# A change to a kernel

A Trainium2 kernel in Tile for eight cores. Each change is traced through the code before it is run; then its result is given, and at the end why.

## The inputs

From the reference program:

~~~python
kernel_name = 'mk_sandwich_d1_jaxref_r8_c51f67'
~~~

The reference program's inputs, by name, type and shape, before any split over the cores:

~~~text
L0_attn_hidden_states: bfloat16 [1, 1024, 256]
L0_attn_q_a_w: bfloat16 [192, 256]
L0_attn_q_a_ln_w: bfloat16 [192]
L0_attn_q_b_w: bfloat16 [3072, 192]
L0_attn_kv_a_w: bfloat16 [1088, 256]
L0_attn_kv_a_ln_w: bfloat16 [64]
L0_attn_kv_b_w: bfloat16 [4096, 64]
L0_attn_o_w: bfloat16 [256, 2048]
L0_attn_sp_q_w: bfloat16 [256, 256]
L0_attn_sp_k_w: bfloat16 [256, 256]
L0_attn_sp_v_w: bfloat16 [256, 256]
L0_attn_sp_o_w: bfloat16 [256, 256]
L0_attn_gate_w: bfloat16 [2, 256]
L0_attn_gate_b: bfloat16 [2]
L0_ffn_up_kernel: bfloat16 [256, 1024]
L0_ffn_up_bias: bfloat16 [1024]
L0_ffn_down_kernel: bfloat16 [1024, 256]
L0_ffn_down_bias: bfloat16 [256]
~~~

## The kernel

This version passes the check below.

~~~python
import numpy as np
import ml_dtypes
from concourse import bass, mybir
BF = mybir.dt.bfloat16
F32 = mybir.dt.float32
I32 = mybir.dt.int32
ACT = mybir.ActivationFunctionType
OP = mybir.AluOpType
AX = mybir.AxisListType
ROWS = ("core_a", "core_b", "hbm")
GROUPS = [list(range(8))]
SC_MAIN = 192.0 ** -0.5
SC_PAT = 0.25
L_MIN, L_MAX = 1e-25, 1e25
def input_shard_spec():
    return {
        "L0_attn_hidden_states": (None, ROWS, None),
        "L0_attn_q_b_w": (ROWS, None),
        "L0_attn_kv_b_w": (ROWS, None),
        "L0_attn_o_w": (None, ROWS),
        "L0_attn_sp_q_w": (ROWS, None),
        "L0_attn_sp_k_w": (ROWS, None),
        "L0_attn_sp_v_w": (ROWS, None),
        "L0_ffn_up_kernel": (None, ROWS),
        "L0_ffn_down_kernel": (ROWS, None),
    }
def _rope_tables():
    inv = 1.0 / 10000.0 ** (np.arange(0, 64, 2, dtype=np.float32) / 64)
    ang = np.outer(inv, np.arange(1024, dtype=np.float32)).astype(np.float32)
    ang = np.tile(ang, (4, 1)).reshape(128, 2, 512)
    sign = np.where(np.arange(128) % 64 < 32, -1.0, 1.0)[:, None, None]
    return np.stack([np.cos(ang), sign * np.sin(ang)], 2).astype(ml_dtypes.bfloat16)
def kernel(tc, ins, outs):
    nc = tc.nc
    rope_d = nc.inline_tensor(_rope_tables(), name="rope_tab")
    pid = nc.sync.partition_id()
    with (
        tc.sbuf_pool(name="sb", bufs=1) as sb,
        tc.sbuf_pool(name="pp", bufs=6) as pp,
        tc.sbuf_pool(name="fb", bufs=2) as fb,
        tc.psum_pool(name="ps", bufs=3) as ps,
        tc.psum_pool(name="pb", bufs=1) as pb,
        tc.psum_pool(name="pa", bufs=1) as pa,
        tc.manual_schedule(),
    ):
        _body(tc, nc, ins, outs[0], rope_d, pid, sb, pp, fb, ps, pb, pa)
def _body(tc, nc, ins, out_d, rope_d, pid, sb, pp, fb, ps, pb, pa):
    def s_tile(shape=(128, 2, 512), dt=F32):
        return ps.tile(list(shape), dt, name="s", tag="s")
    def a_tile(shape, dt):
        return pa.tile(shape, dt, name="a", tag="a")
    def b_tile(shape=(128, 512), dt=F32):
        return pb.tile(list(shape), dt, name="b", tag="b")
    def T(shape, dt, name):
        return sb.tile(shape, dt, name=name)
    qa = ins["L0_attn_q_a_w"]
    kva = ins["L0_attn_kv_a_w"]
    qb = ins["L0_attn_q_b_w"]
    x = T([128, 256], BF, "x")
    w1 = T([128, 256], BF, "w1")
    w2 = T([128, 256], BF, "w2")
    w3 = T([128, 256], BF, "w3")
    w4 = T([128, 256], BF, "w4")
    qbn = T([128, 2, 192], BF, "qbn")
    qbp = T([128, 192], BF, "qbp")
    kvb = T([128, 4, 64], BF, "kvb")
    lnq = T([128, 2], BF, "lnq")
    lnk = T([128, 1], BF, "lnk")
    gb = T([128, 2], BF, "gb")
    rope = T([128, 2, 2, 512], BF, "rope")
    wq = T([128, 512], BF, "wq")
    ow = T([128, 2, 256], BF, "ow")
    spo = T([128, 2, 256], BF, "spo")
    ubias = T([1, 1024], BF, "ubias")
    dbias = T([1, 256], BF, "dbias")
    nc.scalar.preload_act_table_set("abs_reciprocal_sqrt_and_small")
    nc.sync.dma_start(out=x[:], in_=ins["L0_attn_hidden_states"][0, :, :])
    nc.scalar.dma_start(out=w3[34:66, :], in_=ins["L0_attn_sp_q_w"][:, :])
    nc.sync.dma_start(out=w1[:], in_=qa[0:128, :])
    nc.sync.dma_start(out=w2[0:64, :], in_=qa[128:192, :])
    nc.scalar.dma_start(out=w3[66:98, :], in_=ins["L0_attn_sp_k_w"][:, :])
    nc.scalar.dma_start(out=qbn[:], in_=qb[:, :].rearrange("(h r) c -> r h c", h=2)[0:128])
    nc.sync.dma_start(out=kvb[:], in_=ins["L0_attn_kv_b_w"][:, :].rearrange("(g d) c -> d g c", g=4))
    qln = ins["L0_attn_q_a_ln_w"]
    kln = ins["L0_attn_kv_a_ln_w"]
    for hh in range(2):
        nc.sync.dma_start(out=qbp[64 * hh:64 * hh + 64, :], in_=qb[192 * hh + 128:192 * hh + 192, :])
    nc.sync.dma_start(out=gb[:], in_=ins["L0_attn_gate_b"][:].unsqueeze(0).broadcast_to([128, 2]))
    nc.sync.dma_start(out=lnk[0:64, :], in_=kln[:].unsqueeze(1))
    nc.sync.dma_start(out=lnk[64:128, :], in_=kln[:].unsqueeze(1))
    nc.sync.dma_start(out=w4[:], in_=kva[bass.ds(pid * 128 + 64, 128), :])
    nc.sync.dma_start(out=rope[:], in_=rope_d[:, :, :, :])
    idt = T([128, 128], BF, "idt")
    ident = idt[:]
    nc.gpsimd.memset(ident, 0.0)
    nc.gpsimd.affine_select(out=ident, in_=ident, compare_op=OP.not_equal, fill=1.0, base=0,
                            pattern=[[-1, 128]], channel_multiplier=1)
    nc.gpsimd.dma_start(out=w2[64:128, :], in_=kva[0:64, :])
    nc.gpsimd.dma_start(out=w3[2:34, :], in_=ins["L0_attn_sp_v_w"][:, :])
    nc.gpsimd.dma_start(out=w3[0:2, :], in_=ins["L0_attn_gate_w"][:, :])
    nc.gpsimd.dma_start(out=lnq[0:64, 1:2], in_=qln[128:192].unsqueeze(1))
    nc.gpsimd.dma_start(out=lnq[:, 0:1], in_=qln[0:128].unsqueeze(1))
    zt = T([128, 512], BF, "zt")
    nc.vector.memset(zt[:], 0.0)
    def warm(t, k, n=256):
        for _ in range(k):
            nc.tensor.matmul(t, lhsT=zt[:, 0:128], rhs=zt[:, 0:n], start=True, stop=True, skip_group_check=True)
    ones = T([1, 128], BF, "ones")
    eps5 = T([128, 1], F32, "eps5")
    eps6 = T([128, 1], F32, "eps6")
    vown = T([128, 72], BF, "vown")
    PQ = T([128, 1024], BF, "PQ")
    PK = T([128, 1024], BF, "PK")
    wTp = T([128, 2, 256], BF, "wTp")
    pv = T([128, 8, 2, 17], BF, "pv")
    nc.vector.memset(eps5[:], 1e-5)
    nc.vector.memset(eps6[:], 1e-6)
    nc.vector.memset(ones[:], 1.0)
    nc.vector.memset(wTp[:], 0.0)
    nc.vector.memset(pv[:, :, :, 16:17], 1.0)
    onesb = T([128, 1], BF, "onesb")
    nc.vector.memset(onesb[:], 1.0)
    nc.vector.memset(vown[:, 64:72], 0.0)
    nc.vector.memset(vown[:, 64:66], 1.0)
    hT_all = T([128, 8, 2, 128], BF, "hT_all")
    hqT_all = T([128, 8, 2, 128], BF, "hqT_all")
    V = T([128, 8, 72], BF, "V")
    K0 = T([128, 8, 128], BF, "K0")
    K1 = T([128, 8, 128], BF, "K1")
    wovd = T([128, 8, 2, 256], BF, "wovd")
    upq_all = T([128, 8, 2, 128], BF, "upq_all")
    dnq_all = T([128, 8, 256], BF, "dnq_all")
    rc0 = T([128, 8, 64], BF, "rc0")
    rc1 = T([128, 8, 64], BF, "rc1")
    rcp = T([128, 8, 32], BF, "rcp")
    fl_all = T([128, 8, 16], BF, "fl_all")
    res_all = T([128, 8, 256], BF, "res_all")
    cc_ctx = tc.collective(replica_groups=GROUPS, shared_outs=[hT_all[:], hqT_all[:], V[:], K0[64:128], K1[0:64],
                           wovd[:], upq_all[:], dnq_all[:], rc0[:], rc1[:], rcp[:], res_all[:], fl_all[:]], sems=13)
    with cc_ctx as cc:
        sems = list(cc.sems)
        def send(dst, src, pat, sem, rearr=False):
            kw = {"rearrange" if rearr else "repeat": pat}
            return cc.remote_dma_broadcast_einops(dst, src, remote_sem=sem, **kw)
        def stats(src, name):
            st = T([128, 6], F32, name + "st")
            mv = T([128, 2], F32, name + "mv")
            rs = T([128, 1], F32, name + "rs")
            nc.vector.bn_stats(out=st[:], in_=src)
            nc.vector.bn_aggr(out=mv[:], in_=st[:])
            nc.scalar.activation(out=rs[:], in_=mv[:, 1:2], func=ACT.Abs_reciprocal_sqrt, bias=eps5[:])
            nc.scalar.preload_act_table_set("natural_log_exp_and_others")
            return mv, rs
        mv, rs = stats(x[:], "l0")
        h = T([128, 256], BF, "h")
        for c in range(2):
            cs = slice(128 * c, 128 * c + 128)
            nc.vector.tensor_scalar(out=h[:, cs], in0=x[:, cs], scalar1=mv[:, 0:1], scalar2=rs[:], op0=OP.subtract, op1=OP.mult)
        wT = T([128, 2, 354], BF, "wT")
        tw = b_tile((128, 2, 512), BF)
        dz = s_tile()
        m1 = s_tile()
        warm(dz[:, 0, :], 6, 512)
        for c in range(2):
            nc.tensor.transpose(tw[:, c, 0:128], w1[:, 128 * c:128 * c + 128], ident)
        hT = T([128, 2, 128], BF, "hT")
        ht_ps = a_tile([128, 128], BF)
        nc.tensor.transpose(ht_ps[:], h[:, 0:128], ident)
        nc.tensor.matmul(dz[:, 1, 0:128], lhsT=h[:, 128:256], rhs=ident, start=True, stop=True)
        nc.vector.tensor_copy(hT[:, 0, :], ht_ps[:])
        nc.vector.tensor_copy(hT[:, 1, :], dz[:, 1, 0:128])
        tw3 = a_tile([128, 2, 98], BF)
        for c in range(2):
            nc.tensor.transpose(tw3[:, c, :], w3[0:98, 128 * c:128 * c + 128], ident[0:98, 0:98])
        for c in range(2):
            nc.tensor.transpose(tw[:, c, 128:256], w2[:, 128 * c:128 * c + 128], ident)
        i0 = [send(hT_all[:, :, c, :], hT[:, c, :], "R p n -> S p R n", sems[12 * c]) for c in range(2)]
        lnqf = T([128, 1], F32, "lnqf")
        nc.scalar.copy(wT[:, :, 256:290], tw3[:, :, 0:34])
        wv = wTp[:].rearrange("p c (k r h d) -> p c k r h d", k=2, r=2, h=2)
        for k in range(2):
            for r in range(2):
                nc.scalar.copy(wv[:, :, k, r, :, 0:16], tw3[:, :, 34 + 32 * k:66 + 32 * k].rearrange("p c (h d) -> p c h d", h=2))
        nc.vector.tensor_copy(wT[:, :, 0:256], tw[:, :, 0:256])
        nc.vector.tensor_copy(lnqf[:], lnq[:, 0:1])
        nat = a_tile([128, 512], F32)
        warm(dz[:, 0, :], 2, 512)
        for c in range(2):
            nc.tensor.matmul(nat[:, 0:258], lhsT=hT[:, c, :], rhs=wT[:, c, 0:258], start=(c == 0), stop=(c == 1))
        for c, n in ((0, 128), (1, 64)):
            cs = slice(128 * c, 128 * c + n)
            for col, wd, l, r in ((0, 64, qbp[:, cs], ident[:, 0:64]), (64, 64, qbn[:, 0, cs], kvb[:, 0, :]),
                                  (128, 64, qbn[:, 1, cs], kvb[:, 2, :]), (192, 64, qbp[:, cs], ident[:, 64:128])):
                nc.tensor.matmul(m1[0:n, c, col:col + wd], lhsT=l, rhs=r, start=(col == 0), stop=True, skip_group_check=True)
        mw = T([128, 2, 256], BF, "mw")
        nc.vector.memset(mw[64:128, 1, :], 0.0)
        nc.vector.tensor_scalar(out=mw[:, 0, :], in0=m1[:, 0, 0:256], scalar1=lnqf[:], scalar2=None, op0=OP.mult)
        nc.vector.tensor_scalar(out=mw[0:64, 1, :], in0=m1[0:64, 1, 0:256], scalar1=lnq[0:64, 1:2], scalar2=None, op0=OP.mult)
        ss = T([128, 2], F32, "ss")
        junk = T([128, 192], BF, "junk")
        rr = T([128, 2], F32, "rr")
        gt = T([128, 6], F32, "gt")
        nc.scalar.activation(out=junk[:], in_=nat[:, 0:192], func=ACT.Square, scale=192.0 ** -0.5, accum_out=ss[:, 0:1])
        nc.scalar.activation(out=junk[:, 0:64], in_=nat[:, 192:256], func=ACT.Square, scale=0.125, accum_out=ss[:, 1:2])
        nc.scalar.activation(out=rr[:], in_=ss[:], func=ACT.Ln, bias=eps6[:])
        nc.scalar.activation(out=rr[:], in_=rr[:], func=ACT.Exp, scale=-0.5)
        def proj(dst, wtile, cols, src, g):
            for c in range(2):
                nc.tensor.matmul(dst, lhsT=wtile[:, c, cols], rhs=src[:, 4 * g:4 * g + 4, c, :], start=(c == 0), stop=(c == 1))
        def half(g):
            return slice(512 * g, 512 * g + 512)
        pqt = s_tile()[:, 0, :]
        pkt = s_tile()[:, 0, :]
        for c in range(2):
            cc.wait_inc(sems[12 * c], i0[c], acquire=[hT_all[:, :, c, :]])
            for q, t in enumerate((pqt, pkt)):
                nc.tensor.matmul(t, lhsT=wTp[:, c, 128 * q:128 * q + 128], rhs=hT_all[:, 0:4, c, :], start=(c == 0), stop=(c == 1))
        nc.scalar.copy(PQ[:, half(0)], pqt)
        hq = T([128, 256], BF, "hq")
        hqT = T([128, 2, 128], BF, "hqT")
        cT = T([128, 128], BF, "cT")
        cdup = T([128, 2, 64], BF, "cdup")
        nc.vector.tensor_scalar(out=hq[:], in0=h[:], scalar1=rr[:, 0:1], scalar2=None, op0=OP.mult)
        nc.vector.tensor_copy(PK[:, 0:256], pkt[:, 0:256])
        nc.vector.tensor_scalar(out=cdup[:], in0=nat[:, 192:256].unsqueeze(1).broadcast_to([128, 2, 64]), scalar1=rr[:, 1:2],
                                scalar2=None, op0=OP.mult)
        nc.vector.tensor_tensor(out=gt[:, 0:2], in0=nat[:, 256:258], in1=gb[:], op=OP.add)
        nc.vector.tensor_copy(PK[:, 256:512], pkt[:, 256:512])
        Wq = T([128, 2, 256], BF, "Wq")
        m2 = b_tile((128, 2, 256), F32)
        for f in range(2):
            for c, ww in enumerate((w1, w2)):
                nc.tensor.matmul(m2[:, f, :], lhsT=ww[:, 128 * f:128 * f + 128], rhs=mw[:, c, :], start=(f == 0 and c == 0),
                                 stop=(c == 1), skip_group_check=True)
        Q0 = T([128, 1024], BF, "Q0")
        Q1 = T([128, 1024], BF, "Q1")
        owT = T([128, 2, 256], BF, "owT")
        spoT = T([128, 2, 256], BF, "spoT")
        G = T([128, 8, 2], F32, "G")
        ctx = T([128, 2, 8, 64], BF, "ctx")
        ctp = T([128, 8, 32], BF, "ctp")
        wk = T([128, 2, 128], BF, "wk")
        RA = {}
        def bg_hq():
            hqct = a_tile([128, 3, 128], BF)
            for c in range(2):
                nc.tensor.transpose(hqct[:, c, :], hq[:, 128 * c:128 * c + 128], ident)
            nc.tensor.transpose(hqct[:, 2, :], cdup[:].rearrange("p a b -> p (a b)"), ident)
            nc.vector.tensor_copy(hqT[:], hqct[:, 0:2, :])
            RA["i1"] = send(hqT_all[:], hqT[:], "R p c n -> S p R c n", sems[1])
            nc.vector.tensor_scalar(out=cT[:], in0=hqct[:, 2, :], scalar1=lnk[:], scalar2=None, op0=OP.mult)
            i = send(K0[64:128], cT[64:128, :], "R p n -> S p R n", sems[2])
            i += send(K1[0:64], cT[0:64, :], "R p n -> S p R n", sems[2])
            RA["i2"] = i
        def bg_pk1():
            t = s_tile()
            proj(t[:, 0, :], wTp, slice(128, 256), hT_all, 1)
            for c in range(2):
                nc.tensor.matmul(t[:, 1, 128 * c:128 * c + 128], lhsT=w4[:, 128 * c:128 * c + 128], rhs=ident, start=(c == 0),
                                 stop=True, skip_group_check=True)
            nc.vector.tensor_copy(PK[:, half(1)], t[:, 0, :])
            bg_Wq()
            nc.vector.tensor_copy(wk[:], t[:, 1, 0:256].rearrange("p (c n) -> p c n", c=2))
        def bg_Wq():
            nc.vector.tensor_copy(Wq[:], m2[:])
        def bg_pq1():
            t = b_tile()
            proj(t[:], wTp, slice(0, 128), hT_all, 1)
            nc.vector.tensor_copy(PQ[:, half(1)], t[:])
        def bg_pv():
            pvt = a_tile([128, 8, 2, 16], F32)
            for r in range(8):
                for c in range(2):
                    nc.tensor.matmul(pvt[:, r], lhsT=hT_all[:, r, c, :], rhs=wT[:, c, 258:290], start=(r == 0 and c == 0),
                                     stop=(c == 1), skip_group_check=True)
            nc.vector.tensor_copy(pv[:, :, :, 0:16], pvt[:])
        def rot_load(dst, src, p0, n):
            for a in range(p0, p0 + n, 64):
                nc.sync.dma_start(out=dst[a:a + 32, :], in_=src[a + 32:a + 64, :])
                (nc.gpsimd if n > 64 else nc.sync).dma_start(out=dst[a + 32:a + 64, :], in_=src[a:a + 32, :])
        def bg_k(g):
            t = b_tile()
            proj(t[:], wk, slice(0, 128), hT_all, g)
            ra, rb = RA["k", g] = T([128, 512], BF, f"rak{g}"), T([128, 512], BF, f"rbk{g}")
            nc.vector.tensor_copy(ra[:], t[:])
            rot_load(rb, ra, 0, 128)
        def fin_k(g, part):
            ra, rb = RA["k", g]
            if part == 0:
                nc.gpsimd.tensor_tensor(out=ra[:], in0=ra[:], in1=rope[:, g, 0, :], op=OP.mult)
                nc.gpsimd.tensor_tensor(out=rb[:], in0=rb[:], in1=rope[:, g, 1, :], op=OP.mult)
                return
            for b, K in enumerate((K0, K1)):
                rs_ = slice(64 * b, 64 * b + 64)
                nc.vector.tensor_tensor(out=K[rs_, 4 * g:4 * g + 4, :].rearrange("p a b -> p (a b)"), in0=ra[rs_, :], in1=rb[rs_, :],
                                        op=OP.add)
        QB = (Q0, Q1)
        def bg_q(g, j):
            t = b_tile()
            proj(t[:], Wq, slice(128 * j, 128 * j + 128), hqT_all, g)
            if j == 0:
                RA["q", g] = T([128, 512], BF, f"rbq{g}")
            nc.vector.tensor_copy(QB[j][:, half(g)], t[:])
            rot_load(RA["q", g], QB[j][:, half(g)], 64 * j, 64)
        def fin_q(g, part):
            rb = RA["q", g]
            eng = nc.gpsimd if part else nc.vector
            Q = QB[part]
            rs_ = slice(64 * part, 64 * part + 64)
            eng.tensor_tensor(out=rb[rs_, :], in0=rb[rs_, :], in1=rope[rs_, g, 1, :], op=OP.mult)
            eng.tensor_tensor(out=Q[rs_, half(g)], in0=Q[rs_, half(g)], in1=rope[rs_, g, 0, :], op=OP.mult)
            eng.tensor_tensor(out=Q[rs_, half(g)], in0=Q[rs_, half(g)], in1=rb[rs_, :], op=OP.add)
        def bg_gate():
            nc.vector.tensor_copy(vown[:, 0:64], cdup[:, 0, :])
            nc.vector.tensor_tensor(out=gt[:, 2:3], in0=gt[:, 1:2], in1=gt[:, 0:1], op=OP.subtract)
            nc.vector.tensor_tensor(out=gt[:, 3:4], in0=gt[:, 0:1], in1=gt[:, 1:2], op=OP.subtract)
            nc.scalar.activation(out=gt[:, 2:4], in_=gt[:, 2:4], func=ACT.Exp)
        xc = T([128, 256], F32, "xc")
        vxe = T([128, 1], F32, "vxe")
        def bg_gate2():
            nc.gpsimd.tensor_scalar(out=vxe[:], in0=mv[:, 1:2], scalar1=1e-5, scalar2=None, op0=OP.add)
            nc.gpsimd.tensor_scalar(out=xc[:], in0=x[:], scalar1=mv[:, 0:1], scalar2=None, op0=OP.subtract)
            nc.vector.tensor_scalar(out=gt[:, 2:4], in0=gt[:, 2:4], scalar1=1.0, scalar2=None, op0=OP.add)
            nc.vector.reciprocal(gt[:, 0:2], gt[:, 2:4])
            nc.vector.tensor_copy(vown[:, 66:68], gt[:, 0:2])
            nc.vector.tensor_tensor(out=vown[:, 68:70], in0=gt[:, 0:2], in1=vown[:, 66:68], op=OP.subtract)
        def bg_bgloads():
            nc.sync.dma_start(out=wq[:, 0:256].rearrange("p (c n) -> p c n", c=2),
                              in_=ins["L0_ffn_up_kernel"][:, :].rearrange("(c p) n -> p c n", p=128))
            nc.sync.dma_start(out=wq[:, 256:512], in_=ins["L0_ffn_down_kernel"][:, :])
            nc.sync.dma_start(out=ow[:], in_=ins["L0_attn_o_w"][:, :].rearrange("(c p) n -> p c n", p=128))
            nc.sync.dma_start(out=spo[:], in_=ins["L0_attn_sp_o_w"][:, :].rearrange("(c p) n -> p c n", p=128))
            nc.sync.dma_start(out=ubias[:], in_=ins["L0_ffn_up_bias"][:].unsqueeze(0))
            nc.sync.dma_start(out=dbias[:], in_=ins["L0_ffn_down_bias"][:].unsqueeze(0))
        def bg_owT(src, dst):
            t = a_tile([128, 2, 256], BF)
            for c in range(2):
                for d in range(2):
                    nc.tensor.transpose(t[:, d, 128 * c:128 * c + 128], src[:, c, 128 * d:128 * d + 128], ident)
            nc.vector.tensor_copy(dst[:], t[:])
        wov = T([128, 2, 256], BF, "wov")
        wsum = T([128, 2, 2], F32, "wsum")
        def centre(w, k):
            p = nc.gpsimd if k else nc.vector
            nc.vector.tensor_reduce(out=wsum[:, k, :], in_=w[:], axis=AX.X, op=OP.add)
            p.tensor_scalar(out=wsum[:, k, :], in0=wsum[:, k, :], scalar1=1.0 / 256, scalar2=None, op0=OP.mult)
            for d in range(2):
                p.tensor_scalar(out=w[:, d, :], in0=w[:, d, :], scalar1=wsum[:, k, d:d + 1], scalar2=None, op0=OP.subtract)
        def bg_wov():
            t = b_tile((128, 2, 256), F32)
            for hd in range(2):
                for d in range(2):
                    nc.tensor.matmul(t[64 * d:64 * d + 64, hd, :], lhsT=kvb[:, 2 * hd + 1, :], rhs=owT[:, hd, :],
                                     start=(hd == 0), stop=True, skip_group_check=True)
            nc.vector.tensor_scalar(out=wov[:], in0=t[:], scalar1=lnk[:], scalar2=None, op0=OP.mult)
        wt = T([128, 16, 32], BF, "wt")
        am = T([128, 16], F32, "am")
        iv = T([128, 16], F32, "iv")
        xq = T([128, 16, 32], F32, "xq")
        c2 = T([128, 16, 32], F32, "c2")
        c4 = T([128, 16, 32], F32, "c4")
        wqq = T([128, 512], BF, "wqq")
        def bg_quant():
            v = p = nc.vector
            yield v.transpose(wt[:].rearrange("p a b -> p (a b)"), wq[:])
            yield v.tensor_reduce(out=am[:], in_=wt[:], axis=AX.X, op=OP.max, apply_absolute_value=True)
            v.tensor_scalar(out=am[:], in0=am[:], scalar1=1e-30, scalar2=None, op0=OP.max)
            v.tensor_scalar(out=am[:].bitcast(I32), in0=am[:].bitcast(I32), scalar1=0x7F800000, scalar2=None, op0=OP.bitwise_and)
            v.reciprocal(iv[:], am[:])
            v.tensor_scalar(out=iv[:], in0=iv[:], scalar1=4.0 * (1.0 + 2.0 ** -10), scalar2=None, op0=OP.mult)
            yield v.tensor_scalar(out=am[:], in0=am[:], scalar1=0.25, scalar2=None, op0=OP.mult)
            yield p.tensor_tensor(out=xq[:], in0=wt[:], in1=iv[:].unsqueeze(2).broadcast_to([128, 16, 32]), op=OP.mult)
            yield v.tensor_scalar(out=xq[:], in0=xq[:], scalar1=6.0, scalar2=-6.0, op0=OP.min, op1=OP.max)
            yield v.tensor_scalar(out=c2[:].bitcast(I32), in0=xq[:].bitcast(I32), scalar1=0x7F800000, scalar2=None, op0=OP.bitwise_and)
            yield v.tensor_scalar(out=c2[:], in0=c2[:], scalar1=1.0, scalar2=None, op0=OP.max)
            yield v.scalar_tensor_tensor(out=c4[:], in0=c2[:], scalar=1.5 * 2.0 ** 22, in1=xq[:], op0=OP.mult, op1=OP.add)
            yield v.scalar_tensor_tensor(out=xq[:], in0=c2[:], scalar=-1.5 * 2.0 ** 22, in1=c4[:], op0=OP.mult, op1=OP.add)
            yield v.tensor_tensor(out=wt[:], in0=xq[:], in1=am[:].unsqueeze(2).broadcast_to([128, 16, 32]), op=OP.mult)
            yield v.transpose(wqq[:], wt[:].rearrange("p a b -> p (a b)"))
        def pstats(src, name):
            st = T([128, 6], F32, name + "st")
            mv = T([128, 2], F32, name + "mv")
            rs = T([128, 1], F32, name + "rs")
            nc.vector.bn_stats(out=st[:], in_=src)
            nc.vector.bn_aggr(out=mv[:], in_=st[:])
            nc.scalar.activation(out=rs[:], in_=mv[:, 1:2], func=ACT.Abs_reciprocal_sqrt, bias=eps5[:])
            return mv, rs
        def post(at, sfx, hook=lambda: None):
            v = nc.vector
            v1, rs1, rs2, cv, t1 = (T([128, 1], F32, n + sfx) for n in ("v1", "rs1", "rs2", "cv", "t1"))
            jk = T([128, 256], BF, "jk" + sfx)
            jq = T([128, 256], BF, "jq" + sfx)
            y1 = T([128, 256], F32, "y1" + sfx)
            nc.scalar.activation(out=jq[:], in_=at, func=ACT.Square, scale=1.0 / 16, accum_out=v1[:])
            v.scalar_tensor_tensor(out=jk[:], in0=at, scalar=2.0 / 256, in1=xc[:], op0=OP.mult, op1=OP.mult, accum_out=cv[:])
            nc.scalar.activation(out=rs1[:], in_=v1[:], func=ACT.Abs_reciprocal_sqrt, bias=eps5[:])
            nc.scalar.activation(out=t1[:], in_=v1[:], func=ACT.Identity, scale=rs1[:], bias=cv[:])
            nc.scalar.activation(out=rs2[:], in_=t1[:], func=ACT.Abs_reciprocal_sqrt, scale=rs1[:], bias=vxe[:])
            nc.scalar.preload_act_table_set("gelu_apprx_tanh_and_others")
            v.scalar_tensor_tensor(out=y1[:], in0=at, scalar=rs1[:], in1=x[:], op0=OP.mult, op1=OP.add)
            h2 = T([128, 256], BF, "h2" + sfx)
            h2T = T([128, 2, 128], BF, "h2T" + sfx)
            v.tensor_scalar(out=h2[:], in0=y1[:], scalar1=mv[:, 0:1], scalar2=rs2[:], op0=OP.subtract, op1=OP.mult)
            FS = ((0, 3), (3, 6), (6, 8))
            ups = [s_tile((128, 4, 128)) for _ in FS]
            for (f0, f1), up in zip(FS, ups):
                for f in range(f0, f1):
                    nc.tensor.matmul(up[:, f - f0, :], lhsT=ubias[:, 128 * f:128 * f + 128], rhs=ones[:], start=(f == f0),
                                     stop=False, skip_group_check=True)
            warm(b_tile()[:], 5, 512)
            h2_ps = b_tile((128, 2, 128), BF)
            dn = a_tile([128, 512], F32)
            dno = dn[:, 0:256]
            for c in range(2):
                nc.tensor.transpose(h2_ps[:, c, :], h2[:, 128 * c:128 * c + 128], ident)
            v.tensor_copy(h2T[:], h2_ps[:])
            nc.tensor.matmul(dno, lhsT=ones[:], rhs=dbias[:], start=True, stop=False)
            gT = T([128, 8, 128], BF, "gT" + sfx)
            for (f0, f1), up in zip(FS, ups):
                for f in range(f0, f1):
                    for c in range(2):
                        nc.tensor.matmul(up[:, f - f0, :], lhsT=upq_all[:, f, c, :], rhs=h2T[:, c, :], start=False,
                                         stop=(c == 1), skip_group_check=True)
                nc.scalar.activation(out=gT[:, f0:f1, :], in_=up[:, 0:f1 - f0, :], func=ACT.Gelu_apprx_tanh)
            nc.scalar.preload_act_table_set("abs_reciprocal_sqrt_and_small")
            hook()
            for f in range(8):
                nc.tensor.matmul(dno, lhsT=gT[:, f, :], rhs=dnq_all[:, f, :], start=False, stop=(f == 7))
            mv3, rs3 = pstats(dno, "l3" + sfx)
            e3 = T([128, 256], F32, "e3" + sfx)
            res = T([128, 256], BF, "res" + sfx)
            v.tensor_scalar(out=e3[:], in0=dno, scalar1=mv3[:, 0:1], scalar2=None, op0=OP.subtract)
            v.scalar_tensor_tensor(out=res[:], in0=e3[:], scalar=rs3[:], in1=y1[:], op0=OP.mult, op1=OP.add)
            return res
        K0f = K0[:].rearrange("p a b -> p (a b)")
        K1f = K1[:].rearrange("p a b -> p (a b)")
        P = lambda g: [("p", g, b, kp) for kp in range(4) for b in range(2)]
        M = lambda g, b: [("m", g, b, kp) for kp in range(4)]
        steps = P(0) + P(1) + M(0, 0) + M(1, 0) + M(0, 1) + M(1, 1)
        accs = {}
        used = set()
        def s_mm(sts):
            ts = [s_tile() for _ in sts]
            for t, (kind, g, b, kp) in zip(ts, sts):
                for j in range(2):
                    kk, qq = ((K0f, Q0[:]), (K1f, Q1[:]))[b] if kind == "m" else (PK[:], PQ[:])
                    rg = slice(0, 128) if kind == "m" else slice(64 * j + 32 * b, 64 * j + 32 * b + 32)
                    kt = 2 * kp + j
                    nc.tensor.matmul(t[:, j, :], lhsT=kk[rg, 128 * kt:128 * kt + 128], rhs=qq[rg, half(g)], start=True, stop=True)
            ps_ = []
            for t, st in zip(ts, sts):
                p = pp.tile([128, 2, 512], BF, name="p", tag="p")
                nc.scalar.activation(out=p[:], in_=t[:], func=ACT.Exp, scale=(SC_PAT if st[0] == "p" else SC_MAIN))
                ps_.append(p)
            return ps_
        def acc_of(kind, g, b):
            key = ("p",) if kind == "p" else (g, b)
            if key not in accs:
                accs[key] = b_tile() if kind == "m" and g == 0 else a_tile([128, 512], F32)
            return key, accs[key]
        def pv_mm(st, p):
            kind, g, b, kp = st
            key, acc = acc_of(kind, g, b)
            for j in range(2):
                kt = 2 * kp + j
                for qt in range(4):
                    if kind == "m":
                        o = acc[:, 65 * qt:65 * qt + 65]
                        v = V[:, kt, 0:65]
                    else:
                        o = acc[:, 136 * b + 68 * g + 17 * qt:136 * b + 68 * g + 17 * qt + 17]
                        v = pv[:, kt, b, :]
                    nc.tensor.matmul(o, lhsT=p[:, j, 128 * qt:128 * qt + 128], rhs=v, start=(key not in used),
                                     stop=(kt == 7), skip_group_check=True)
                    used.add(key)
        RL = T([128, 6, 8], F32, "RL")
        rlg = T([128, 6, 8], F32, "rlg")
        nc.vector.memset(RL[:, 0:4, 4:8], 1.0)
        def fin_p():
            a = accs[("p",)][:, 0:272].rearrange("p (b q c) -> p b q c", b=2, c=17)
            rl, rg = (t[:, 4:6, :] for t in (RL, rlg))
            nc.vector.reciprocal(rl, a[:, :, :, 16])
            nc.vector.tensor_tensor(out=rg, in0=rl, in1=G[:, :, 1].unsqueeze(1).broadcast_to([128, 2, 8]), op=OP.mult)
            nc.vector.tensor_tensor(out=ctp[:].rearrange("p q (b c) -> p b q c", b=2), in0=a[:, :, :, 0:16],
                                    in1=rg.unsqueeze(3).broadcast_to([128, 2, 8, 16]), op=OP.mult)
        def fin_m(g, b):
            a = accs[(g, b)][:, 0:260].rearrange("p (q c) -> p q c", c=65)
            rl, rg = (t[:, 2 * g + b, 0:4] for t in (RL, rlg))
            nc.vector.reciprocal(rl, a[:, :, 64])
            nc.vector.tensor_tensor(out=rg, in0=rl, in1=G[:, 4 * g:4 * g + 4, 0], op=OP.mult)
            nc.vector.tensor_tensor(out=ctx[:, b, 4 * g:4 * g + 4, :], in0=a[:, :, 0:64],
                                    in1=rg.unsqueeze(2).broadcast_to([128, 4, 64]), op=OP.mult)
        qz = bg_quant()
        def quant(n):
            for _ in range(n):
                next(qz, None)
        fl = T([128, 4], F32, "fl")
        flb = T([128, 16], BF, "flb")
        fcol = T([128, 1], BF, "fcol")
        flag = T([1, 1], I32, "flag")
        def flag_send():
            v = nc.vector
            r = RL[:].rearrange("p a b -> p (a b)")
            v.tensor_reduce(out=fl[:, 0:1], in_=r, axis=AX.X, op=OP.max)
            v.tensor_reduce(out=fl[:, 1:2], in_=r, axis=AX.X, op=OP.min)
            v.tensor_scalar(out=fl[:, 0:1], in0=fl[:, 0:1], scalar1=1.0 / L_MIN, scalar2=None, op0=OP.is_le)
            v.scalar_tensor_tensor(out=fl[:, 2:3], in0=fl[:, 1:2], scalar=1.0 / L_MAX, in1=fl[:, 0:1], op0=OP.is_ge, op1=OP.mult)
            v.tensor_scalar(out=flb[:], in0=fl[:, 2:3].broadcast_to([128, 16]), scalar1=-1.0, scalar2=1.0, op0=OP.mult, op1=OP.add)
            i = send(fl_all[:], flb[:], "R p n -> S p R n", sems[10])
            cc.wait_inc(sems[10], i, acquire=[fl_all[:]])
        def flag_reduce():
            nc.vector.tensor_reduce(out=fcol[:], in_=fl_all[:, :, 0], axis=AX.X, op=OP.max)
            t = b_tile((1, 16))
            nc.tensor.matmul(t[:, 0:1], lhsT=fcol[:], rhs=onesb[:], start=True, stop=True)
            nc.vector.tensor_copy(flag[:], t[:, 0:1])
        t3 = {}
        def pair_copy():
            w = wovd[64:128].rearrange("p (i a) b n -> p i a b n", a=2)
            nc.gpsimd.tensor_copy(w[:, :, 0], w[:, :, 1])
        cxT = T([128, 10, 128], BF, "cxT")
        def tr4(src, n, k):
            t = s_tile((128, 4, 128), BF)
            for j in range(n):
                nc.tensor.transpose(t[:, j, :], src(j), ident)
            return t
        W = {}
        def ev_p0():
            cc.wait_inc(sems[1], RA["i1"], acquire=[hqT_all[:]])
            cc.wait_inc(sems[2], RA["i2"], acquire=[K0[64:128], K1[0:64]])
        def ev_v():
            W["i3"] = send(V[:], vown[:], "R p n -> S p R n", sems[3])
        def ev_vw():
            cc.wait_inc(sems[3], W["i3"], acquire=[V[:]])
        def ev_G():
            nc.vector.tensor_tensor(out=G[:], in0=V[:, :, 66:68], in1=V[:, :, 68:70], op=OP.add)
        def ev_wov():
            i = send(wovd[:], wov[:], "R p b n -> S p R b n", sems[4])
            cc.wait_inc(sems[4], i, acquire=[wovd[:]])
        def ev_quant():
            i = send(upq_all[:], wqq[:, 0:256].rearrange("p (c n) -> p c n", c=2), "R p c n -> S p R c n", sems[5])
            i += send(dnq_all[:], wqq[:, 256:512], "R p n -> S p R n", sems[5])
            cc.wait_inc(sems[5], i, acquire=[upq_all[:], dnq_all[:]])
        def ev_ctp():
            i = send(rcp[:], ctp[:], "R p S f -> S p R f", sems[6], True)
            cc.wait_inc(sems[6], i, acquire=[rcp[:]])
        def ev_c0():
            i = send(rc0[:], ctx[:, 0], "R p S f -> S p R f", sems[7], True)
            cc.wait_inc(sems[7], i, acquire=[rc0[:]])
        def tr_p():
            t = tr4(lambda j: rcp[:, 4 * j:4 * j + 4, :].rearrange("p a b -> p (a b)"), 2, 0)
            nc.vector.tensor_copy(cxT[:, 8:10, :], t[:, 0:2, :])
        def tr_0():
            t = tr4(lambda j: rc0[:, 2 * j:2 * j + 2, :].rearrange("p a b -> p (a b)"), 4, 0)
            nc.vector.tensor_copy(cxT[:, 0:4, :], t[:])
        L = lambda f, *a: (lambda: f(*a))
        bg = {
            0: [bg_hq, bg_pk1, bg_pv, bg_bgloads, ev_p0],
            2: [bg_pq1],
            4: [L(bg_k, 0)],
            5: [bg_gate, L(quant, 1)],
            6: [L(bg_k, 1)],
            7: [L(quant, 1)],
            8: [L(bg_q, 0, 0), L(fin_k, 0, 0)],
            9: [bg_gate2, ev_v, L(quant, 1)],
            10: [L(bg_q, 1, 0), L(fin_k, 1, 0)],
            11: [L(fin_k, 0, 1), L(quant, 1)],
            12: [L(bg_q, 0, 1), L(fin_q, 0, 0)],
            13: [L(fin_k, 1, 1)],
            14: [L(bg_q, 1, 1), ev_vw, ev_G],
            15: [L(fin_q, 1, 0), L(fin_q, 0, 1)],
            17: [L(quant, 1)],
            18: [ev_ctp],
            19: [L(bg_owT, ow, owT), L(centre, owT, 0)],
            20: [L(fin_q, 1, 1), L(quant, 1)],
            22: [L(quant, 1)],
            23: [bg_wov, ev_wov],
            24: [L(quant, 1)],
            25: [ev_c0],
            26: [L(quant, 1)],
            27: [L(bg_owT, spo, spoT), pair_copy, L(centre, spoT, 1)],
            28: [L(quant, 1)],
            29: [L(quant, 1)],
            30: [L(quant, 9)],
        }
        after_pv = {
            15: [fin_p],
            19: [lambda: fin_m(0, 0)],
            23: [lambda: fin_m(1, 0)],
            27: [lambda: fin_m(0, 1)],
            31: [lambda: fin_m(1, 1)],
        }
        pend = []
        def pop():
            m, a, b = pend.pop(0)
            pv_mm(a, b)
            for f in after_pv.get(m, ()):
                f()
        n = 0
        while n < len(steps):
            m, lag = (2, 4) if steps[n][0] == "p" else (1, 2)
            pend += [(n + k, steps[n + k], p) for k, p in enumerate(s_mm(steps[n:n + m]))]
            for k in range(n, n + m):
                for _ in range(min(2, len(pend) - lag - (n + m - 1 - k))):
                    pop()
                for f in bg.get(k, ()):
                    f()
            n += m
        while pend:
            pop()
        i = send(rc1[:], ctx[:, 1], "R p S f -> S p R f", sems[8], True)
        nc.scalar.preload_act_table_set("abs_reciprocal_sqrt_and_small")
        att = a_tile([128, 512], F32)
        at = att[:, 0:256]
        tr_p()
        tr_0()
        dz2 = b_tile()
        warm(dz2[:, 0:512], 3, 512)
        for r in range(2):
            nc.tensor.matmul(at, lhsT=cxT[:, 8 + r, :], rhs=spoT[:, r, :], start=(r == 0), stop=False)
        for r in range(4):
            nc.tensor.matmul(at, lhsT=cxT[:, r, :], rhs=wovd[:, 2 * r, 0, :], start=False, stop=False)
        cc.wait_inc(sems[8], i, acquire=[rc1[:]])
        flag_send()
        ev_quant()
        for e, eng in ((0, nc.vector.tensor_copy), (1, nc.scalar.copy)):
            t1 = tr4(lambda j: rc1[:, 4 * e + 2 * j:4 * e + 2 * j + 2, :].rearrange("p a b -> p (a b)"), 2, 0)
            eng(cxT[:, 4 + 2 * e:6 + 2 * e, :], t1[:, 0:2, :])
        for r in range(4):
            nc.tensor.matmul(at, lhsT=cxT[:, 4 + r, :], rhs=wovd[:, 2 * r, 1, :], start=False, stop=(r == 3))
        res = post(at, "", flag_reduce)
        for k in range(2):
            rows = slice(64 * k, 64 * k + 64)
            i = send(res_all[rows], res[rows, :], "R p n -> S p R n", sems[9 + 2 * k])
            cc.wait_inc(sems[9 + 2 * k], i, acquire=[res_all[rows]])
            nc.sync.dma_start(out=out_d[0, :, :].rearrange("(r p) d -> p r d", p=128)[rows], in_=res_all[rows])
    bad = nc.values_load(flag[0:1, 0:1], min_val=0, max_val=1024)
    with tc.If(bad > 0):
        for hd in range(4):
            b, pat = hd % 2, hd >= 2
            kk, qq = (PK[32 * b:32 * b + 32], PQ[32 * b:32 * b + 32]) if pat else ((K0f, Q0[:]), (K1f, Q1[:]))[b]
            sc = SC_PAT if pat else SC_MAIN
            w = 17 if pat else 65
            for qt in range(8):
                nm_ = f"{hd}{qt}"
                t = s_tile()
                for j in range(2):
                    nc.tensor.matmul(t[:, j, :], lhsT=qq[:, 128 * qt:128 * qt + 128], rhs=kk[:, 512 * j:512 * j + 512], start=True, stop=True)
                mx = fb.tile([128, 2], F32, name="mx", tag="mx")
                nc.vector.tensor_reduce(out=mx[:, 0:1], in_=t[:], axis=AX.XY, op=OP.max)
                nc.vector.tensor_scalar(out=mx[:, 1:2], in0=mx[:, 0:1], scalar1=-sc, scalar2=None, op0=OP.mult)
                p = fb.tile([128, 1024], BF, name="fp", tag="fp")
                nc.scalar.activation(out=p[:].rearrange("p (a b) -> p a b", a=2), in_=t[:], func=ACT.Exp, bias=mx[:, 1:2], scale=sc)
                tp = b_tile((128, 8, 128), BF)
                for kt in range(8):
                    nc.tensor.transpose(tp[:, kt, :], p[:, 128 * kt:128 * kt + 128], ident)
                pT = fb.tile([128, 8, 128], BF, name="fpT", tag="fpT")
                nc.vector.tensor_copy(pT[:], tp[:])
                o = a_tile([128, 512], F32)
                for kt in range(8):
                    nc.tensor.matmul(o[:, 0:w], lhsT=pT[:, kt, :], rhs=pv[:, kt, b, :] if pat else V[:, kt, 0:65],
                                     start=(kt == 0), stop=(kt == 7))
                rl = fb.tile([128, 2], F32, name="frl", tag="frl")
                nc.vector.reciprocal(rl[:, 0:1], o[:, w - 1:w])
                nc.vector.tensor_tensor(out=rl[:, 1:2], in0=rl[:, 0:1], in1=G[:, qt, 1 if pat else 0:2 if pat else 1], op=OP.mult)
                dst = ctp[:, qt, 16 * b:16 * b + 16] if pat else ctx[:, b, qt, :]
                nc.vector.tensor_scalar(out=dst, in0=o[:, 0:w - 1], scalar1=rl[:, 1:2], scalar2=None, op0=OP.mult)
        with tc.collective(replica_groups=GROUPS, shared_outs=[rc0[:], rc1[:], rcp[:], res_all[:]], sems=2) as cc:
            sems = list(cc.sems)
            i = send(rcp[:], ctp[:], "R p S f -> S p R f", sems[0], True)
            i += send(rc0[:], ctx[:, 0], "R p S f -> S p R f", sems[0], True)
            i += send(rc1[:], ctx[:, 1], "R p S f -> S p R f", sems[0], True)
            cc.wait_inc(sems[0], i, acquire=[rcp[:], rc0[:], rc1[:]])
            for src, n, c0, k in ((rcp, 2, 8, 4), (rc0, 4, 0, 2), (rc1, 4, 4, 2)):
                t = tr4(lambda j: src[:, k * j:k * j + k, :].rearrange("p a b -> p (a b)"), n, 0)
                nc.vector.tensor_copy(cxT[:, c0:c0 + n, :], t[:, 0:n, :])
            nc.scalar.preload_act_table_set("abs_reciprocal_sqrt_and_small")
            att = a_tile([128, 512], F32)
            at = att[:, 0:256]
            for r in range(10):
                rhs = spoT[:, r - 8, :] if r >= 8 else wovd[:, 2 * (r % 4), r // 4, :]
                nc.tensor.matmul(at, lhsT=cxT[:, r, :], rhs=rhs, start=(r == 0), stop=(r == 9))
            res = post(at, "f")
            i = send(res_all[:], res[:], "R p n -> S p R n", sems[1])
            cc.wait_inc(sems[1], i, acquire=[res_all[:]])
        nc.sync.dma_start(out=out_d[0, :, :].rearrange("(r p) d -> p r d", p=128), in_=res_all[:])
~~~

## The check

Each version is built for the chip and then run in the instruction-level simulator with its race detector on. The run must end, and the outputs must be finite and agree with the reference within bounds. A version can fail by a data race, a semaphore race, a deadlock, NaN or inf, wrong values, a read of memory that it has not written, or a refusal by the build. The simulator fills memory that was never written with NaN and refuses most reads of bytes that still belong to an earlier tile. Tile gives a tile its slot at its first write; tiles of one tag take their slots in the order in which the code first writes them, while other ready work may be reordered; a deadlock over slots is found when the kernel is built.

## Change 1, to the kernel above

~~~diff
--- before.py
+++ after.py
@@ -80,11 +80,11 @@
     nc.sync.dma_start(out=w2[0:64, :], in_=qa[128:192, :])
     nc.scalar.dma_start(out=w3[66:98, :], in_=ins["L0_attn_sp_k_w"][:, :])
     nc.scalar.dma_start(out=qbn[:], in_=qb[:, :].rearrange("(h r) c -> r h c", h=2)[0:128])
+    nc.sync.dma_start(out=qbp[0:64, :], in_=qb[128:192, :])
     nc.sync.dma_start(out=kvb[:], in_=ins["L0_attn_kv_b_w"][:, :].rearrange("(g d) c -> d g c", g=4))
     qln = ins["L0_attn_q_a_ln_w"]
     kln = ins["L0_attn_kv_a_ln_w"]
-    for hh in range(2):
-        nc.sync.dma_start(out=qbp[64 * hh:64 * hh + 64, :], in_=qb[192 * hh + 128:192 * hh + 192, :])
+    nc.sync.dma_start(out=lnq[:, 0:1], in_=qln[0:128].unsqueeze(1))
     nc.sync.dma_start(out=gb[:], in_=ins["L0_attn_gate_b"][:].unsqueeze(0).broadcast_to([128, 2]))
     nc.sync.dma_start(out=lnk[0:64, :], in_=kln[:].unsqueeze(1))
     nc.sync.dma_start(out=lnk[64:128, :], in_=kln[:].unsqueeze(1))
@@ -99,7 +99,6 @@
     nc.gpsimd.dma_start(out=w3[2:34, :], in_=ins["L0_attn_sp_v_w"][:, :])
     nc.gpsimd.dma_start(out=w3[0:2, :], in_=ins["L0_attn_gate_w"][:, :])
     nc.gpsimd.dma_start(out=lnq[0:64, 1:2], in_=qln[128:192].unsqueeze(1))
-    nc.gpsimd.dma_start(out=lnq[:, 0:1], in_=qln[0:128].unsqueeze(1))
     zt = T([128, 512], BF, "zt")
     nc.vector.memset(zt[:], 0.0)
     def warm(t, k, n=256):
@@ -136,7 +135,7 @@
     fl_all = T([128, 8, 16], BF, "fl_all")
     res_all = T([128, 8, 256], BF, "res_all")
     cc_ctx = tc.collective(replica_groups=GROUPS, shared_outs=[hT_all[:], hqT_all[:], V[:], K0[64:128], K1[0:64],
-                           wovd[:], upq_all[:], dnq_all[:], rc0[:], rc1[:], rcp[:], res_all[:], fl_all[:]], sems=13)
+                           wovd[:], upq_all[:], dnq_all[:], rc0[:], rc1[:], rcp[:], res_all[:], fl_all[:]], sems=15)
     with cc_ctx as cc:
         sems = list(cc.sems)
         def send(dst, src, pat, sem, rearr=False):
@@ -151,6 +150,7 @@
             nc.scalar.activation(out=rs[:], in_=mv[:, 1:2], func=ACT.Abs_reciprocal_sqrt, bias=eps5[:])
             nc.scalar.preload_act_table_set("natural_log_exp_and_others")
             return mv, rs
+        nc.gpsimd.dma_start(out=qbp[64:128, :], in_=qb[320:384, :])
         mv, rs = stats(x[:], "l0")
         h = T([128, 256], BF, "h")
         for c in range(2):
@@ -401,7 +401,7 @@
             h2 = T([128, 256], BF, "h2" + sfx)
             h2T = T([128, 2, 128], BF, "h2T" + sfx)
             v.tensor_scalar(out=h2[:], in0=y1[:], scalar1=mv[:, 0:1], scalar2=rs2[:], op0=OP.subtract, op1=OP.mult)
-            FS = ((0, 3), (3, 6), (6, 8))
+            FS = ((0, 2), (2, 5), (5, 8))
             ups = [s_tile((128, 4, 128)) for _ in FS]
             for (f0, f1), up in zip(FS, ups):
                 for f in range(f0, f1):
@@ -423,9 +423,9 @@
                                          stop=(c == 1), skip_group_check=True)
                 nc.scalar.activation(out=gT[:, f0:f1, :], in_=up[:, 0:f1 - f0, :], func=ACT.Gelu_apprx_tanh)
             nc.scalar.preload_act_table_set("abs_reciprocal_sqrt_and_small")
-            hook()
             for f in range(8):
                 nc.tensor.matmul(dno, lhsT=gT[:, f, :], rhs=dnq_all[:, f, :], start=False, stop=(f == 7))
+            hook()
             mv3, rs3 = pstats(dno, "l3" + sfx)
             e3 = T([128, 256], F32, "e3" + sfx)
             res = T([128, 256], BF, "res" + sfx)
@@ -628,11 +628,11 @@
         for r in range(4):
             nc.tensor.matmul(at, lhsT=cxT[:, 4 + r, :], rhs=wovd[:, 2 * r, 1, :], start=False, stop=(r == 3))
         res = post(at, "", flag_reduce)
-        for k in range(2):
-            rows = slice(64 * k, 64 * k + 64)
-            i = send(res_all[rows], res[rows, :], "R p n -> S p R n", sems[9 + 2 * k])
-            cc.wait_inc(sems[9 + 2 * k], i, acquire=[res_all[rows]])
-            nc.sync.dma_start(out=out_d[0, :, :].rearrange("(r p) d -> p r d", p=128)[rows], in_=res_all[rows])
+        rr_ = [slice(32 * k, 32 * k + 32) for k in range(4)]
+        i = [send(res_all[rows], res[rows, :], "R p n -> S p R n", sems[(9, 11, 13, 14)[k]]) for k, rows in enumerate(rr_)]
+        for k, rows in enumerate(rr_):
+            cc.wait_inc(sems[(9, 11, 13, 14)[k]], i[k], acquire=[res_all[rows]])
+            (nc.scalar if k % 2 else nc.sync).dma_start(out=out_d[0, :, :].rearrange("(r p) d -> p r d", p=128)[rows], in_=res_all[rows])
     bad = nc.values_load(flag[0:1, 0:1], min_val=0, max_val=1024)
     with tc.If(bad > 0):
         for hd in range(4):
~~~

### Trace

1. The hunks in order.
 - Hunk 1: the `qbp[0:64]` load moves ahead of `kvb` on the sync queue. The `hh` loop goes, and the `lnq[:, 0:1]` load joins the sync queue.
 - Hunk 2: the gpsimd load of `lnq[:, 0:1]` goes.
 - Hunk 3: `sems=13` becomes `sems=15`.
 - Hunk 4: the `qbp[64:128]` load is issued from gpsimd inside the collective, from `qb[320:384]`.
 - Hunk 5: `FS` becomes `((0, 2), (2, 5), (5, 8))`, touching the tag "s" tiles `ups` and `gT` slices.
 - Hunk 6: `hook()` moves after the eight `dno` matmuls. It touches `fcol`, the tag "b" tile (1,16) and `flag`.
 - Hunk 7: the final send becomes four 32-row pieces on sems 9, 11, 13, 14, all sent first; the waits and output DMAs then alternate sync and scalar.

2. Hunk 1 and hunk 4, the addresses. The old loop read `qb[192 * hh + 128:192 * hh + 192]`, so hh=0 gives 128:192 into `qbp[0:64]` and hh=1 gives 320:384 into `qbp[64:128]`. The new lines read exactly those rows. `kvb` and `gb` are unaltered. Each half is 64 rows of 192 columns, BF to BF, so no cast is involved.

3. Are both halves of `qbp` written before the first read? The first readers are the `m1` matmuls with `l = qbp[:, cs]`, `r = ident[:, 0:64]` and `ident[:, 64:128]`, over all 128 partitions. They come after `mv, rs = stats(...)`, the transposes and the `nat` matmuls. The gpsimd load is written before `stats`, hence earlier in trace order. Tile derives the dependency from tile access, so the PE matmul waits for both DMA semaphores. The suspicion closes on the position of `nc.gpsimd.dma_start(out=qbp[64:128, :] ...)` above `m1`.

4. Does a plain DMA inside `with cc_ctx as cc` matter? `bg_bgloads` and `rot_load` already issue ordinary DMAs inside the same block, including from gpsimd (`nc.gpsimd if n > 64`). `qbp` is not in `shared_outs`, so no peer writes it. The DMA is neither a transpose nor an accumulate.

5. `lnq[:, 0:1]` on sync: `qln` is assigned on the line directly before `kln`, both above the new load. `lnq` is allocated at the top. The reader `nc.vector.tensor_copy(lnqf[:], lnq[:, 0:1])` comes later, and `lnq[0:64, 1:2]` keeps its gpsimd load; the two columns are disjoint bytes. A one-element run per partition is an inefficient write below 512 B, which the Trainium skill's DMA page says becomes a read-modify-write. Could two such writes to adjacent 2-byte columns of `lnq` disturb each other? They were both in flight from the gpsimd queue before, and nothing ordered them there either. Column 0 and column 1 are named as separate bytes by the access patterns, so a checker working on bytes finds no overlap. The page describes this as a rate effect, not as a lost write for plain copies.

6. Hunk 3, semaphores. Indices in use are: `sems[12 * c]` gives 0 and 12; 1 through 8 for the events; 10 for flags; previously 9 and 11 for results. The new tuple `(9, 11, 13, 14)` adds 13 and 14. With `sems=15` the list is 0 to 14, so both exist, and none is used twice. The 256 hardware semaphores of a core leave room in principle; the builder's own reserve is not visible, and the rise is two. The second collective keeps `sems=2`, with indices 0 and 1.

7. Hunk 5, `FS`. Sizes are 2, 3, 3, total 8, contiguous. Each `up` is `(128, 4, 128)` F32, 2048 bytes, within one bank of its slot, and the "s" slot holds the maximum, 2×512 F32 = 4096 bytes, two banks. PSUM is 3×2 banks for s, one for b, one for a: 8 in all, unaltered.
 The bias loop sets `start=(f == f0)`: f=0, f=2, f=5. Each is the first matmul in its own bank, clearing the bits there; f=1, 3, 4, 6, 7 find bits clear and overwrite at their columns. Then `start=False` matmuls add on set bits. In `gT[:, f0:f1, :]` the slices 0:2, 2:5, 5:8 cover 0..7, read through `up[:, 0:f1 - f0, :]`, at most three. So all of `gT` is written and no unwritten column of `up` is read.

8. Hunk 6, `hook()`. On the first `post`, `hook` is `flag_reduce`; it allocates a "b" tile (1,16) after `h2_ps`. The b pool has one slot; `h2_ps` was read last by `v.tensor_copy(h2T[:], h2_ps[:])`, well before. First-write order on "b" remains warm tile, `h2_ps`, then the hook's tile. No "b" tile is first written between the old and new places.
 Is there an accumulation clash? The hook's matmul has `start=True` in the b bank, `dno` sits in the a bank, and the `dno` group is already closed by `stop=(f == 7)`. No bank is shared.

9. Engine order around the hook. PE: eight `dno` matmuls, then the hook's matmul, which waits for `fcol`. DVE: `fcol` reduce of `fl_all`, then `flag` copy, then `bn_stats` of `dno`. The `fl_all` wait is `cc.wait_inc(sems[10], i, acquire=[fl_all[:]])` inside `flag_send`, executed before `post`. Peers send their flags before reaching their own `post`, so no circular wait arises. `fcol` does not depend on `dno`, and `dno` does not depend on the hook. The `flag` tile is written before `values_load(flag[0:1, 0:1])`, and the fallback `post(at, "f")` uses the empty lambda. No deadlock.

10. Hunk 7, the row slices. k=0..3 give 0:32, 32:64, 64:96, 96:128, together 128. `res[rows, :]` is `[32, 256]`, the destination `res_all[rows]` `[32, 8, 256]`, pattern `"R p n -> S p R n"` as before with p=32. Would the send accept 32 partitions? Other sends use 128 and 64 (`K0[64:128]`); a hidden rule for 32 is not printed. The start partitions 0, 32, 64, 96 are quadrant starts.

11. Issuing all four sends before any wait: each has its own semaphore and disjoint rows, so no increment of one send can satisfy another's wait. `i` is now a list and `i[k]` pairs with the k-th semaphore; the tuple index matches in both places. The DMA page's warning about two in-flight DMAs sharing one semaphore is met by separate semaphores. Earlier, `i0` was likewise two sends outstanding on sems 0 and 12. The name `rr_` does not shadow `rr`, which `hq` uses earlier.

12. Output DMAs. Piece k writes `out_d` rows `(r p)` with p in `rows`, disjoint across k, from sync for k=0, 2 and scalar for k=1, 3. Each follows `wait_inc` with `acquire=[res_all[rows]]`. Does that acquire order a scalar DMA too? The acquire is by tile region rather than by an engine argument; existing acquires feed PE (`V`), DVE (`fl_all`) and sync consumers alike. The region match is exact, so the scalar DMA depends on its own piece.

13. Fallback path: `res_all` is again a shared output and is rewritten under the `If`, after reads by scalar and sync DMAs. Could a peer's fallback write hit `res_all` while a local scalar DMA still reads? The second collective lists `res_all[:]` in `shared_outs`, which makes its entry answer for local earlier readers, tracked by tile on whichever queue. The rewrite of `out_d` likewise follows those DMAs as a tracked DRAM write. All cores see the same flag maximum, so branches agree.

14. SBUF growth is nil: no new tile is allocated. No instruction gains an illegal operand; scalar DMAs are HWDGE plain copies.

15. Weighing: no fault was followed to a failure. The riskiest new access is the scalar-queue read of `res_all[32:64]` and `res_all[96:128]`, closed by `cc.wait_inc(..., i[k], acquire=[res_all[rows]])`. Residual doubt lies in the unseen send's handling of 32 rows and two added semaphores. The forecast is a pass.

Verdict before the run: it passes the check (chance of passing: 85 in 100).

### Result

The version passed the check.

## Why change 1 passed

A near version read memory that it had not written, or went out of bounds:

~~~text
concourse.bass_interp.WorkerFailure: Worker process crashed during simulation: 1 (exit code 1), 2 (exit code 1), 3 (exit code 1), 4 (exit code 1), 5 (exit code 1), 6 (exit code 1), 7 (exit code 1), 8 (exit code 1)
Worker 1 raised ValueError: qbp_122: access pattern [[12288, 2], [1, 12288]] at element offset 0, with 2-byte elements, spans bytes [0, 24576) of each partition, counted from the tensor's first byte there, but the tensor's bytes there are [0, 384). On trn2 a run past the end does not wrap into the next partition: it lands on whatever is allocated after the tensor in the same one. Keep the access inside the tensor, or allocate one tensor that covers the whole range
[cut]
~~~

From that version to this one:

~~~diff
--- before.py
+++ after.py
@@ -81,8 +81,9 @@
     nc.scalar.dma_start(out=w3[66:98, :], in_=ins["L0_attn_sp_k_w"][:, :])
     nc.scalar.dma_start(out=qbn[:], in_=qb[:, :].rearrange("(h r) c -> r h c", h=2)[0:128])
+    nc.sync.dma_start(out=qbp[0:64, :], in_=qb[128:192, :])
     nc.sync.dma_start(out=kvb[:], in_=ins["L0_attn_kv_b_w"][:, :].rearrange("(g d) c -> d g c", g=4))
     qln = ins["L0_attn_q_a_ln_w"]
     kln = ins["L0_attn_kv_a_ln_w"]
-    nc.sync.dma_start(out=qbp[:].rearrange("(h r) c -> h r c", h=2), in_=qb[:, :].rearrange("(h r) c -> h r c", h=2)[:, 128:192, :])
+    nc.sync.dma_start(out=lnq[:, 0:1], in_=qln[0:128].unsqueeze(1))
     nc.sync.dma_start(out=gb[:], in_=ins["L0_attn_gate_b"][:].unsqueeze(0).broadcast_to([128, 2]))
     nc.sync.dma_start(out=lnk[0:64, :], in_=kln[:].unsqueeze(1))
@@ -150,5 +151,5 @@
             nc.scalar.preload_act_table_set("natural_log_exp_and_others")
             return mv, rs
-        nc.gpsimd.dma_start(out=lnq[:, 0:1], in_=qln[0:128].unsqueeze(1))
+        nc.gpsimd.dma_start(out=qbp[64:128, :], in_=qb[320:384, :])
         mv, rs = stats(x[:], "l0")
         h = T([128, 256], BF, "h")
~~~

The place most easily broken is the load of `qbp`, a `[128, 192]` BF tile whose two 64-partition halves come from rows 128:192 and 320:384 of `qb`. The version writes them with two DMAs, `out=qbp[0:64, :]` from sync and `out=qbp[64:128, :]` from gpsimd. In each, the SBUF side steps partitions in dim 0 only, one row at a time.

The near version used one DMA with `out=qbp[:].rearrange("(h r) c -> h r c", h=2)`. Its leading dim steps 64 rows, and `r` is left as a later dim that steps whole rows. The message shows the result: `[[12288, 2], [1, 12288]]`, where 64 x 192 = 12288 elements became a run inside one partition. That run is 24576 bytes against a row of 384.

The deciding rule is in the Trainium skill's DMA page: a DMA takes the partitions of its SBUF side from dim 0 alone. That page and the message agree that a run past the row's end does not wrap. The same `(h r) c` view on the DRAM side, as for `qbn`, names no partitions.

Both halves are written in the code before the `m1` matmuls that read `qbp[:, cs]`, so Tile orders those reads. The four result pieces have disjoint rows and separate semaphores 9, 11, 13 and 14.

On a chip. No chip run of this version is shown, and a pass in the simulator leaves that open.

The trace in hindsight. The forecast was right. Step 2 decided the addresses and step 3 the order of write and read. Neither stated that partitions must come from dim 0, the rule the near version broke.

Step 6 is false in "none is used twice": `sems[2]` and `sems[5]` each carry two sends, whose counts are summed in one `i`. Indices 13 and 14 are each used once.

Step 9 is false: "executed before `post`". `cc.wait_inc` executes nothing by default; the later read of `fl_all` by the `fcol` reduce waits.

Step 13 is false: "the same flag maximum". `flag` is the sum over 128 partitions of per-partition maxima, from the matmul with `onesb`; it is still equal on every core.

Step 13's account of the second collective's entry was a guess, and whether the fallback arm ran is not shown. The pass settles for the simulator that 32-row sends and 15 semaphores are accepted, the doubts of steps 6 and 10.

To carry over. When separate DMAs into partition ranges of an SBUF tile are merged or split, check that the SBUF-side pattern steps partitions only in dim 0. A `(h r) c -> h r c` view is safe on the DRAM side, but on the SBUF side it leaves `r`, which steps partitions, in a later dim.
